# A change to a kernel

A Trainium2 kernel in raw Bass. Each change is traced through the code before it is run; then its result is given, and at the end why.

## The reference

~~~python
import numpy as np
import jax
import jax.numpy as jnp
def _softmax(x, axis=-1):
    return jax.nn.softmax(x, axis=axis)
def _gelu(x):
    return jax.nn.gelu(x, approximate=True)
def _silu(x):
    return jax.nn.silu(x)
def _sigmoid(x):
    return jax.nn.sigmoid(x)
def _layernorm(x, axis=-1, eps=1e-05):
    m = jnp.mean(x, axis=axis, keepdims=True)
    v = jnp.var(x, axis=axis, keepdims=True)
    return (x - m) / jnp.sqrt(v + eps)
def _scatter_add(tgt, idx, src, axis=0):
    return tgt.at[idx].add(src)
def _segment_sum(src, seg, n):
    return jax.ops.segment_sum(src, seg, n)
kernel_name = 'mk_rec_standalone_d1_rec_r8_7e6605'
def setup_inputs(seed: int=0):
    np.random.seed(seed)
    _w = jnp.asarray
    def _rec_inputs():
        import jax
        import jax.numpy as jnp
        _rk = jax.random.key(seed)
        r_emb_inputs = 7.22013e-05 + 1.00017 * jax.random.normal(jax.random.fold_in(_rk, 1), (2048, 16, 256), jnp.float32)
        return r_emb_inputs
    r_emb_inputs = _rec_inputs()
    def _L0_rec_setup():
        import jax, jax.numpy as jnp
        import numpy as np
        NUM_FIELDS = 16
        EMBED = 256
        BATCH = 256
        NUM_PAIRS = NUM_FIELDS * (NUM_FIELDS - 1) // 2
        key = jax.random.key(seed)
        k1, k2, k3 = jax.random.split(key, 3)
        emb_inputs = jax.random.normal(k1, (BATCH, NUM_FIELDS, EMBED), dtype=jnp.float32)
        bound = 1.0 / np.sqrt(NUM_PAIRS)
        weight = jax.random.uniform(k2, (NUM_PAIRS, EMBED, EMBED), dtype=jnp.float32, minval=-bound, maxval=bound)
        bias = jax.random.uniform(k3, (NUM_PAIRS, EMBED), dtype=jnp.float32, minval=-bound, maxval=bound)
        return {'emb_inputs': emb_inputs, 'weight': weight, 'bias': bias}
    _L0_rec_all = _L0_rec_setup()
    _L0_rec_in = {k: v for k, v in _L0_rec_all.items() if k in ('weight', 'bias')}
    del _L0_rec_all
    return {'r_emb_inputs': r_emb_inputs, 'L0_rec_weight': _L0_rec_in['weight'], 'L0_rec_bias': _L0_rec_in['bias']}
def reference(r_emb_inputs, L0_rec_weight, L0_rec_bias):
    import jax
    import jax.numpy as jnp
    def _L0_rec_ref(emb_inputs, weight, bias):
        import jax, jax.numpy as jnp
        import numpy as np
        NUM_FIELDS = 16
        EMBED = 256
        BATCH = 256
        NUM_PAIRS = NUM_FIELDS * (NUM_FIELDS - 1) // 2
        row_idx, col_idx = np.triu_indices(NUM_FIELDS, k=1)
        p = emb_inputs[:, row_idx]
        q = emb_inputs[:, col_idx]
        out = jnp.einsum('bpe,pef->bpf', p, weight) * q + bias
        return out
    y = _L0_rec_ref(r_emb_inputs, L0_rec_weight, L0_rec_bias)
    return y
_drawn_inputs = setup_inputs
def setup_inputs(seed=0):
    import zlib
    import numpy as np
    out = dict(_drawn_inputs(seed))
    spreads = {}
    factors = {}
    for name, (base, spread) in spreads.items():
        noise = np.random.default_rng([zlib.crc32(name.encode()), seed]).standard_normal(out[name].shape)
        drawn = base * np.exp(spread * noise) if base else spread * noise
        out[name] = jnp.asarray(drawn.astype(out[name].dtype))
    for name, factor in factors.items():
        out[name] = (out[name] * factor).astype(out[name].dtype)
    return out
~~~

## The kernel

This version passes the check below. Lines that stand in the diff are not repeated here, as marked.

~~~python
from contextlib import ExitStack
import concourse.bass as bass
from concourse import mybir
F32 = mybir.dt.float32
F32R = mybir.dt.float32r
ALU = mybir.AluOpType
ACTF = mybir.ActivationFunctionType
P = 128
FIELDS = 16
EMBED = 256
BATCH = 2048
PAIRS = FIELDS * (FIELDS - 1) // 2
BLOCKS = 2
COLS = BATCH // BLOCKS
# ... lines 15 to 220 stand in the diff
    from concourse.bass_utils import run_bass_kernel_spmd
# ... lines 222 to 233 stand in the diff
    result = run_bass_kernel_spmd(nc, [arrays], core_ids=[0]).results[0]["out"]
    return np.ascontiguousarray(result.transpose(2, 0, 1))
~~~

## The check

Each version is built for the chip and then run in the instruction-level simulator with its race detector on. The run must end, and the outputs must be finite and agree with the reference within bounds. A version can fail by a data race, a semaphore race, a deadlock, NaN or inf, wrong values, a read of memory that it has not written, or a refusal by the build. The simulator fills memory that was never written with NaN and refuses most reads of bytes that still belong to an earlier tile.

## Change 1, to the kernel above

~~~diff
--- before.py
+++ after.py
@@ -15,206 +15,589 @@
 CHUNKS = EMBED // P
 BANK = 512
 TILES = COLS // BANK
-SLOTS = 4
-STAGES = 6
-WBUFS = 3
+SLOTS = FIELDS - 1
+STAGES = 3
+WARMERS = 20
 HI, LO = 0, 1
+PRODUCTS = ((HI, HI), (HI, LO), (LO, HI))
 ROWS = FIELDS - 1
-WARMERS = 20
+SHORTEST = 5
+A11, A12, A22, A21 = 0, 1, 2, 3
+PLAIN_BLOCK = ((A11, A12), (A21, A22))
+S1, S2, S3, S4 = 3, 4, 5, 6
+T1, T2, T3, T4 = 0, 1, 2, 3
+R1, C11_BANK, P5_BANK = 0, 2, 3
 class Unit:
-    def __init__(self, n, blk, i, j, row):
-        self.n, self.blk, self.i, self.j, self.row = n, blk, i, j, row
+    def __init__(self, n, blk, i, j):
+        self.n, self.blk, self.i, self.j = n, blk, i, j
         self.pair = i * (2 * FIELDS - 1 - i) // 2 + j - i - 1
-        self.first = j == FIELDS - 1
+class Turn:
+    def __init__(self, row, k, plain, strassen):
+        self.row, self.k, self.plain, self.strassen = row, k, plain, strassen
+        self.first = k == 0
+        self.last = False
+        self.after = None
+        self.before = None
+        self.period = None
+    def starts(self):
+        return self.after.strassen if self.after else None
 FIRST_FACTORS = [FIELDS - 3, FIELDS - 2] + list(range(FIELDS - 4, -1, -1))
 START = FIRST_FACTORS[0]
 def row_field(row):
     return FIRST_FACTORS[row % ROWS]
-def all_units():
-    units = []
+def periods(row):
+    pairs = FIELDS - 1 - row_field(row)
+    return (pairs - 1) // 2 if pairs >= SHORTEST else 0
+def all_turns():
+    turns, plain, strassen = [], 0, 0
     for row in range(BLOCKS * ROWS):
-        i = row_field(row)
-        for j in range(FIELDS - 1, i, -1):
-            units.append(Unit(len(units), row // ROWS, i, j, row))
-    return units
-UNITS = all_units()
-FIRST_OF_ROW = [u.n for u in UNITS if u.first]
-LAST_OF_ROW = [n - 1 for n in FIRST_OF_ROW[1:]] + [len(UNITS) - 1]
-LAST_USE = {u.j: u.n for u in UNITS if u.blk == 0}
-SPLIT_AT = {(LAST_OF_ROW if row in (1, ROWS, ROWS + 1) else FIRST_OF_ROW)[row - 1]: row
-            for row in range(1, BLOCKS * ROWS)}
-OUTS = CHUNKS * len(UNITS)
-def pieces(o):
-    if o < OUTS - 1:
-        return [(o, slice(0, COLS))]
-    return [(o + t, slice(BANK * t, BANK * (t + 1))) for t in range(TILES)]
+        blk, i = row // ROWS, row_field(row)
+        seconds = list(range(FIELDS - 1, i, -1))
+        leads = len(seconds) - 2 * periods(row)
+        k = 0
+        while seconds:
+            s = None
+            if k >= leads:
+                s = Unit(strassen, blk, i, seconds.pop(0))
+                strassen += 1
+            turn = Turn(row, k, Unit(plain, blk, i, seconds.pop(0)), s)
+            plain += 1
+            turn.period = k - leads if s else None
+            if turns:
+                turn.before = turns[-1]
+                if k > 0:
+                    turns[-1].after = turn
+            turns.append(turn)
+            k += 1
+        turns[-1].last = True
+    return turns
+TURNS = all_turns()
+PLAIN = [t.plain for t in TURNS]
+STRASSEN = [t.strassen for t in TURNS if t.strassen]
+PLACE = {(u.blk, u.i, u.j): (kind, u.n) for kind, units in (("plain", PLAIN), ("strassen", STRASSEN)) for u in units}
+TROWS = [row for row in range(BLOCKS * ROWS) if periods(row)]
+PREPARE = 3
+END_OF_ROW = {t.row: t for t in TURNS if t.last}
+def slot_of(f):
+    return max(f - 1, 0)
+def late_raw(row):
+    return row % ROWS == 0 or row_field(row) == 0
+def splits_next(turn):
+    row = turn.row + 1
+    if row == BLOCKS * ROWS:
+        return False
+    if not periods(turn.row):
+        return turn.last if row % ROWS == 1 else turn.first
+    return turn.period == (3 if late_raw(row) else 0)
+def finishes_split(turn):
+    return splits_next(turn.before) if turn.period else (splits_next(turn) and turn.strassen is None)
+def next_has_t(turn):
+    return turn.last and turn.row + 1 < BLOCKS * ROWS and periods(turn.row + 1) > 0
 def interaction_kernel(nc, xt, wt, bt, out):
     with ExitStack() as ctx:
         def sbuf(name, shape, dtype):
             return ctx.enter_context(nc.sbuf_tensor(name, shape, dtype))
         def sem(name):
             return ctx.enter_context(nc.semaphore(name))
-        fields = sbuf("fields", [P, FIELDS, CHUNKS, COLS], F32)
+        fields = sbuf("fields", [P, SLOTS, CHUNKS, COLS], F32)
         x_split = sbuf("x_split", [P, 2, 2, CHUNKS, COLS], F32R)
-        w_raw = sbuf("w_raw", [P, WBUFS, CHUNKS, EMBED], F32)
-        w_split = sbuf("w_split", [P, WBUFS, 2, CHUNKS, EMBED], F32R)
+        t_raw = sbuf("t_raw", [P, 2, BANK], F32)
+        t_split = sbuf("t_split", [P, 2, 4, BANK], F32R)
+        w_raw = sbuf("w_raw", [P, 2, 4, P], F32)
+        w_plain = sbuf("w_plain", [P, 2, 2, 4, P], F32R)
+        ws_raw = sbuf("ws_raw", [P, 2, 4, P], F32)
+        s_raw = sbuf("s_raw", [P, 3, P], F32)
+        w_strassen = sbuf("w_strassen", [P, 2, 7, P], F32R)
         biases = sbuf("biases", [P, PAIRS * CHUNKS], F32)
         staged = sbuf("staged", [P, STAGES, COLS], F32)
-        zeros = sbuf("zeros", [P, BANK], F32R)
-        sums = ctx.enter_context(nc.psum_tensor("sums", [P, SLOTS, COLS], F32))
-        field_landed = [sem(f"field_landed_{f}") for f in range(FIELDS)]
+        c11 = sbuf("c11", [P, BANK], F32)
+        c21 = sbuf("c21", [P, BANK], F32)
+        c12 = sbuf("c12", [P, 2, BANK], F32)
+        c22 = sbuf("c22", [P, 2, BANK], F32)
+        sums = ctx.enter_context(nc.psum_tensor("sums", [P, CHUNKS, COLS], F32))
+        parts = ctx.enter_context(nc.psum_tensor("parts", [P, 4, BANK], F32))
+        slot_landed = [sem(f"slot_landed_{f}") for f in range(SLOTS)]
         first_landed = [sem(f"first_landed_{t}") for t in range(TILES)]
-        w_landed = [sem(f"w_landed_{b}") for b in range(WBUFS)]
+        w_landed = [sem(f"w_landed_{b}") for b in range(2)]
+        ws_landed = [sem(f"ws_landed_{b}") for b in range(2)]
         bias_landed = sem("bias_landed")
         zeroed = sem("zeroed")
+        x_hi_ready = sem("x_hi_ready")
+        x_lo_ready = sem("x_lo_ready")
+        t_summed = sem("t_summed")
+        t_hi_ready = sem("t_hi_ready")
+        t_lo_ready = sem("t_lo_ready")
         w_hi_ready = sem("w_hi_ready")
         w_lo_ready = sem("w_lo_ready")
-        x_hi_ready = sem("x_hi_ready")
-        x_lo_ready = sem("x_lo_ready")
-        matmul_done = sem("matmul_done")
+        s_summed = sem("s_summed")
+        a11_hi_ready = sem("a11_hi_ready")
+        a11_lo_ready = sem("a11_lo_ready")
+        a12_hi_ready = sem("a12_hi_ready")
+        a12_lo_ready = sem("a12_lo_ready")
+        s123_hi_ready = sem("s123_hi_ready")
+        s123_lo_ready = sem("s123_lo_ready")
+        s4_hi_ready = sem("s4_hi_ready")
+        s4_lo_ready = sem("s4_lo_ready")
+        plain_done = sem("plain_done")
+        chain_done = sem("chain_done")
+        side_done = sem("side_done")
+        copied = sem("copied")
+        c22_added = sem("c22_added")
+        c12_added = sem("c12_added")
         multiplied = sem("multiplied")
+        s_multiplied = sem("s_multiplied")
         biased = sem("biased")
+        s_biased = sem("s_biased")
         stored = [sem(f"stored_{s}") for s in range(STAGES)]
+        c11_stored = sem("c11_stored")
+        c21_stored = sem("c21_stored")
+        c12_stored = [sem(f"c12_stored_{b}") for b in range(2)]
+        c22_stored = [sem(f"c22_stored_{b}") for b in range(2)]
         x_cols = xt.rearrange("n (c p) b -> p n c b", p=P)
         out_cols = out.rearrange("n (c p) b -> p n c b", p=P)
         def tile(t):
             return slice(BANK * t, BANK * (t + 1))
         def block_cols(blk):
             return slice(COLS * blk, COLS * (blk + 1))
+        def block_tile(blk, t):
+            return slice(COLS * blk + BANK * t, COLS * blk + BANK * (t + 1))
+        def wait_second(engine, u):
+            slot = slot_of(u.j)
+            if u.j == 1:
+                engine.wait_ge(slot_landed[slot], 16 * (3 * u.blk + 3))
+            elif u.j != START:
+                engine.wait_ge(slot_landed[slot], 16 * (u.blk + 1))
+            elif u.blk > 0:
+                engine.wait_ge(slot_landed[slot], 16 * u.blk)
         block = ctx.enter_context(nc.Block())
         @block.sync
         def _(sp):
             def load_weights(n):
-                if n >= WBUFS:
-                    sp.wait_ge(w_lo_ready, n - WBUFS + 1)
-                sp.dma_start(w_raw[:, n % WBUFS], wt[:, UNITS[n].pair]).then_inc(w_landed[n % WBUFS], 16)
+                if n >= 2:
+                    sp.wait_ge(w_lo_ready, n - 1)
+                sp.dma_start(w_raw[:, n % 2], wt[:, PLAIN[n].pair]).then_inc(w_landed[n % 2], 16)
+            def load_strassen_weights(n):
+                if n >= 2:
+                    sp.wait_ge(a12_lo_ready, n - 1)
+                    sp.wait_ge(s4_lo_ready, n - 1)
+                sp.dma_start(ws_raw[:, n % 2], wt[:, STRASSEN[n].pair]).then_inc(ws_landed[n % 2], 16)
             def load_field(blk, f):
-                if blk == 1 and f > 0:
-                    sp.wait_ge(multiplied, CHUNKS * (LAST_USE[f] + 1))
-                if blk == 1 and f == 0:
-                    sp.wait_ge(x_lo_ready, TILES * ROWS)
-                sp.dma_start(fields[:, f], x_cols[:, f, :, block_cols(blk)]).then_inc(field_landed[f], 16)
-            def store(n):
-                u = UNITS[n]
-                for m in range(CHUNKS):
-                    o = CHUNKS * n + m
-                    for piece, cols in pieces(o):
-                        sp.wait_ge(biased, piece + 1)
-                        sp.dma_start(out_cols[:, u.pair, m, block_cols(u.blk)][:, cols], staged[:, o % STAGES, cols]
-                                     ).then_inc(stored[o % STAGES], 16)
+                if blk == 1:
+                    kind, n = PLACE[0, 0, f]
+                    if kind == "plain":
+                        sp.wait_ge(multiplied, CHUNKS * (n + 1))
+                    else:
+                        sp.wait_ge(s_multiplied, 4 * (n + 1))
+                sp.dma_start(fields[:, slot_of(f)], x_cols[:, f, :, block_cols(blk)]
+                             ).then_inc(slot_landed[slot_of(f)], 16)
+            def load_in_turn(row, f):
+                sp.wait_ge(t_summed, 4 * (TROWS.index(row) + 1))
+                sp.dma_start(fields[:, slot_of(f)], x_cols[:, f, :, block_cols(row // ROWS)]
+                             ).then_inc(slot_landed[slot_of(f)], 16)
+            def store_plain(u, m):
+                o = CHUNKS * u.n + m
+                sp.wait_ge(biased, o + 1)
+                sp.dma_start(out_cols[:, u.pair, m, block_cols(u.blk)], staged[:, o % STAGES]
+                             ).then_inc(stored[o % STAGES], 16)
+            def store_early(u):
+                sp.wait_ge(s_biased, 4 * u.n + 1)
+                sp.dma_start(out_cols[:, u.pair, 0, block_tile(u.blk, 0)], c11[:]).then_inc(c11_stored, 16)
+                sp.wait_ge(s_biased, 4 * u.n + 2)
+                sp.dma_start(out_cols[:, u.pair, 1, block_tile(u.blk, 0)], c21[:]).then_inc(c21_stored, 16)
+                sp.wait_ge(s_biased, 4 * u.n + 3)
+                sp.dma_start(out_cols[:, u.pair, 1, block_tile(u.blk, 1)], c22[:, u.n % 2]
+                             ).then_inc(c22_stored[u.n % 2], 16)
+            def store_late(turn):
+                store_plain(turn.plain, 1)
+                u = turn.strassen
+                if u:
+                    sp.wait_ge(s_biased, 4 * u.n + 4)
+                    sp.dma_start(out_cols[:, u.pair, 0, block_tile(u.blk, 1)], c12[:, u.n % 2]
+                                 ).then_inc(c12_stored[u.n % 2], 16)
             load_weights(0)
             for t in range(TILES):
-                sp.dma_start(fields[:, START, :, tile(t)], x_cols[:, START, :, tile(t)]
+                sp.dma_start(fields[:, slot_of(START), :, tile(t)], x_cols[:, START, :, tile(t)]
                              ).then_inc(first_landed[t], 16)
             load_weights(1)
             load_field(0, FIELDS - 1)
             load_field(0, FIELDS - 2)
             sp.dma_start(biases[:], bt).then_inc(bias_landed, 16)
-            load_weights(2)
             load_field(0, FIRST_FACTORS[2])
-            for u in UNITS:
-                n = u.n
-                if u.first and 1 <= u.row % ROWS < ROWS - 2:
-                    load_field(u.blk, row_field(u.row + 2))
-                if n + WBUFS < len(UNITS):
-                    load_weights(n + WBUFS)
-                store(n)
-                if u.blk == 0 and u.i == 0 and u.j >= FIRST_FACTORS[2]:
-                    load_field(1, u.j)
-            for s in range(STAGES):
-                stores = sum(len(pieces(o)) for o in range(s, OUTS, STAGES))
-                sp.wait_ge(stored[s], 16 * stores)
+            for turn in TURNS:
+                row, u, s = turn.row, turn.plain, turn.strassen
+                if u.n + 2 < len(PLAIN):
+                    load_weights(u.n + 2)
+                if turn.before:
+                    store_late(turn.before)
+                if turn is TURNS[1]:
+                    load_strassen_weights(0)
+                    load_strassen_weights(1)
+                if s and s.n + 2 < len(STRASSEN):
+                    load_strassen_weights(s.n + 2)
+                if turn.first and 1 <= row % ROWS < ROWS - 3:
+                    load_field(row // ROWS, row_field(row + 2))
+                if turn.k == 1 and row_field(row) == 1:
+                    load_in_turn(row, 0)
+                if turn.k == 1 and row_field(row) == 0:
+                    load_in_turn(row, 1)
+                store_plain(u, 0)
+                if s:
+                    store_early(s)
+                if row == ROWS - 1 and turn.before.row == row:
+                    for done in (turn.before.strassen, turn.before.plain):
+                        if done and done.j >= FIRST_FACTORS[2]:
+                            load_field(1, done.j)
+            store_late(TURNS[-1])
+            for o in range(STAGES):
+                sp.wait_ge(stored[o], 16 * len(range(o, CHUNKS * len(PLAIN), STAGES)))
+            sp.wait_ge(c11_stored, 16 * len(STRASSEN))
+            sp.wait_ge(c21_stored, 16 * len(STRASSEN))
+            for b in range(2):
+                sp.wait_ge(c12_stored[b], 16 * len(STRASSEN[b::2]))
+                sp.wait_ge(c22_stored[b], 16 * len(STRASSEN[b::2]))
         @block.tensor
         def _(pe):
+            def plain(turn, m, t):
+                u = turn.plain
+                if m == 0 and t == 0:
+                    pe.wait_ge(w_lo_ready, u.n + 1)
+                if t == 0 and u.n > 0:
+                    pe.wait_ge(multiplied, CHUNKS * (u.n - 1) + m + 1)
+                if turn.first and m == 0:
+                    pe.wait_ge(x_lo_ready, TILES * turn.row + t + 1)
+                for c in range(CHUNKS):
+                    for w, x in PRODUCTS:
+                        mm = pe.matmul(sums[:, m, tile(t)], w_plain[:, u.n % 2, w, PLAIN_BLOCK[m][c]],
+                                       x_split[:, turn.row % 2, x, c, tile(t)],
+                                       start=(c == 0 and w == HI and x == HI), stop=(c == CHUNKS - 1 and w == LO))
+                if t == TILES - 1:
+                    mm.then_inc(plain_done, 1)
+            def product(bank, weights, samples, opens, closes, done):
+                for w, x in PRODUCTS:
+                    mm = pe.matmul(parts[:, bank], w_strassen[:, w, weights], samples(x),
+                                   start=(opens and w == HI and x == HI), stop=(closes and w == LO),
+                                   skip_group_check=True)
+                mm.then_inc(done, 1)
+            def t_part(k):
+                return lambda x: t_split[:, x, k]
+            def x_part(row, c, t):
+                return lambda x: x_split[:, row % 2, x, c, tile(t)]
+            def first_product(s, row):
+                pe.wait_ge(a11_lo_ready, s.n + 1)
+                if s.n >= 2:
+                    pe.wait_ge(s_multiplied, 4 * (s.n - 2) + 2)
+                product(R1 + s.n % 2, A11, x_part(row, 0, 0), True, False, chain_done)
             pe.wait_ge(zeroed, 1)
             for _ in range(WARMERS):
-                pe.matmul(sums[:, SLOTS - 1, tile(0)], zeros[:, 0:P], zeros[:], start=True, stop=True)
-            for u in UNITS:
-                pe.wait_ge(w_hi_ready, u.n + 1)
-                pe.wait_ge(w_lo_ready, u.n + 1)
-                for m in range(CHUNKS):
-                    o = CHUNKS * u.n + m
-                    if o >= SLOTS:
-                        pe.wait_ge(multiplied, o - SLOTS + 1)
-                    for t in range(TILES):
-                        if u.first and m == 0:
-                            pe.wait_ge(x_hi_ready, TILES * u.row + t + 1)
-                            pe.wait_ge(x_lo_ready, TILES * u.row + t + 1)
-                        for c in range(CHUNKS):
-                            for w, x in ((HI, HI), (HI, LO), (LO, HI)):
-                                mm = pe.matmul(sums[:, o % SLOTS, tile(t)],
-                                               w_split[:, u.n % WBUFS, w, c, P * m:P * (m + 1)],
-                                               x_split[:, u.row % 2, x, c, tile(t)],
-                                               start=(c == 0 and w == HI and x == HI),
-                                               stop=(c == CHUNKS - 1 and w == LO))
-                        if t == TILES - 1 or len(pieces(o)) > 1:
-                            mm.then_inc(matmul_done, 1)
+                pe.matmul(parts[:, C11_BANK], t_split[:, HI, 0, 0:P], t_split[:, HI, 0], start=True, stop=True)
+            for turn in TURNS:
+                row, s = turn.row, turn.strassen
+                coming = turn.starts()
+                if s is None:
+                    plain(turn, 0, 0)
+                    plain(turn, 0, 1)
+                    plain(turn, 1, 0)
+                    if coming:
+                        first_product(coming, row)
+                    plain(turn, 1, 1)
+                    continue
+                chain = R1 + s.n % 2
+                t_rows = TROWS.index(row)
+                plain(turn, 0, 0)
+                pe.wait_ge(s123_lo_ready, s.n + 1)
+                if turn.period == 0:
+                    pe.wait_ge(t_lo_ready, 4 * t_rows + 1)
+                pe.wait_ge(copied, 3 * s.n + 1)
+                product(chain, S2, t_part(T2), False, False, chain_done)
+                plain(turn, 1, 0)
+                if turn.period == 0:
+                    pe.wait_ge(t_lo_ready, 4 * t_rows + 2)
+                if s.n > 0:
+                    pe.wait_ge(c12_added, s.n)
+                product(P5_BANK, S1, t_part(T1), True, False, side_done)
+                if turn.period == 0:
+                    pe.wait_ge(t_lo_ready, 4 * t_rows + 3)
+                pe.wait_ge(copied, 3 * s.n + 2)
+                product(chain, S3, t_part(T3), False, False, chain_done)
+                plain(turn, 0, 1)
+                pe.wait_ge(a12_lo_ready, s.n + 1)
+                product(C11_BANK, A12, x_part(row, 1, 0), False, True, side_done)
+                if turn.period == 0:
+                    pe.wait_ge(t_lo_ready, 4 * t_rows + 4)
+                pe.wait_ge(copied, 3 * s.n + 3)
+                product(chain, A22, t_part(T4), False, True, chain_done)
+                if coming:
+                    first_product(coming, row)
+                plain(turn, 1, 1)
+                pe.wait_ge(s4_lo_ready, s.n + 1)
+                pe.wait_ge(c22_added, s.n + 1)
+                product(P5_BANK, S4, x_part(row, 1, 1), False, True, side_done)
         @block.scalar
         def _(act):
-            def split_weights(n):
-                act.wait_ge(w_landed[n % WBUFS], 16 * (n // WBUFS + 1))
-                if n >= WBUFS:
-                    act.wait_ge(matmul_done, CHUNKS * (n - WBUFS + 1))
-                nc.scalar.copy(w_split[:, n % WBUFS, HI], w_raw[:, n % WBUFS]).then_inc(w_hi_ready, 1)
-            def split_row(row):
+            def round_weights(n):
+                act.wait_ge(w_landed[n % 2], 16 * (n // 2 + 1))
+                if n >= 2:
+                    act.wait_ge(plain_done, CHUNKS * (n - 1))
+                nc.scalar.copy(w_plain[:, n % 2, HI], w_raw[:, n % 2]).then_inc(w_hi_ready, 1)
+            def round_a11(n):
+                act.wait_ge(ws_landed[n % 2], 16 * (n // 2 + 1))
+                if n > 0:
+                    act.wait_ge(chain_done, 4 * (n - 1) + 1)
+                nc.scalar.copy(w_strassen[:, HI, A11], ws_raw[:, n % 2, A11]).then_inc(a11_hi_ready, 1)
+            def round_a12(n):
+                if n > 0:
+                    act.wait_ge(chain_done, 4 * n)
+                nc.scalar.copy(w_strassen[:, HI, A12:A22 + 1], ws_raw[:, n % 2, A12:A22 + 1]).then_inc(a12_hi_ready, 1)
+            def round_s4(n):
+                act.wait_ge(s_summed, n + 1)
+                if n > 0:
+                    act.wait_ge(side_done, 3 * n)
+                nc.scalar.copy(w_strassen[:, HI, S4], ws_raw[:, n % 2, A21]).then_inc(s4_hi_ready, 1)
+            def round_s123(n):
+                act.wait_ge(s_summed, n + 1)
+                if n > 0:
+                    act.wait_ge(chain_done, 4 * (n - 1) + 3)
+                nc.scalar.copy(w_strassen[:, HI, S1:S3 + 1], s_raw[:]).then_inc(s123_hi_ready, 1)
+            def round_row(row, t):
                 blk, i = row // ROWS, row_field(row)
                 if row >= 2:
-                    act.wait_ge(matmul_done, CHUNKS * (LAST_OF_ROW[row - 2] + 1))
-                if row > 0:
-                    act.wait_ge(field_landed[i], 16 * (blk + 1) if i != START else 16)
-                for t in range(TILES):
-                    if row == 0:
-                        act.wait_ge(first_landed[t], 16)
-                    nc.scalar.copy(x_split[:, row % 2, HI, :, tile(t)], fields[:, i, :, tile(t)]
-                                   ).then_inc(x_hi_ready, 1)
-            split_weights(0)
-            split_row(0)
-            split_weights(1)
+                    before = END_OF_ROW[row - 2]
+                    act.wait_ge(plain_done, CHUNKS * (before.plain.n + 1))
+                    if before.strassen:
+                        act.wait_ge(side_done, 3 * (before.strassen.n + 1))
+                if row == 0:
+                    act.wait_ge(first_landed[t], 16)
+                elif i in (0, 1):
+                    act.wait_ge(slot_landed[0], 16 * (3 * blk + 2 - i))
+                else:
+                    act.wait_ge(slot_landed[slot_of(i)], 16 * (blk + 1) if i != START else 16 * blk)
+                nc.scalar.copy(x_split[:, row % 2, HI, :, tile(t)], fields[:, slot_of(i), :, tile(t)]
+                               ).then_inc(x_hi_ready, 1)
+            def round_t(row, k):
+                n = TROWS.index(row)
+                act.wait_ge(t_summed, 4 * n + {T1: 1, T2: 2, T4: 3, T3: 4}[k])
+                if n > 0:
+                    s = END_OF_ROW[TROWS[n - 1]].strassen.n
+                    if k == T1:
+                        act.wait_ge(side_done, 3 * s + 1)
+                    else:
+                        act.wait_ge(chain_done, 4 * s + {T2: 2, T3: 3, T4: 4}[k])
+                nc.scalar.copy(t_split[:, HI, k], t_raw[:, 0 if k in (T1, T4) else 1]).then_inc(t_hi_ready, 1)
+            def copy_p1(s):
+                act.wait_ge(chain_done, 4 * s.n + 1)
+                if s.n > 0:
+                    act.wait_ge(s_multiplied, 4 * (s.n - 1) + 1)
+                nc.scalar.copy(parts[:, C11_BANK], parts[:, R1 + s.n % 2]).then_inc(copied, 1)
+            def copy_u2(s):
+                act.wait_ge(chain_done, 4 * s.n + 2)
+                if s.n >= 2:
+                    act.wait_ge(c12_stored[s.n % 2], 16 * (s.n // 2))
+                nc.scalar.copy(c12[:, s.n % 2], parts[:, R1 + s.n % 2]).then_inc(copied, 1)
+            def copy_u3(s):
+                act.wait_ge(chain_done, 4 * s.n + 3)
+                if s.n >= 2:
+                    act.wait_ge(c22_stored[s.n % 2], 16 * (s.n // 2))
+                nc.scalar.copy(c22[:, s.n % 2], parts[:, R1 + s.n % 2]).then_inc(copied, 1)
+            def add_bias(s, part, m, tile_of):
+                act.wait_ge(s_multiplied, 4 * s.n + part)
+                column = CHUNKS * s.pair + m
+                nc.scalar.activation(tile_of, tile_of, ACTF.Identity, bias=biases[:, column:column + 1]
+                                     ).then_inc(s_biased, 1)
+            round_weights(0)
+            round_row(0, 0)
+            round_row(0, 1)
+            round_weights(1)
             act.wait_ge(bias_landed, 16)
-            for u in UNITS:
-                if u.n + 2 < len(UNITS):
-                    split_weights(u.n + 2)
-                if u.n in SPLIT_AT:
-                    split_row(SPLIT_AT[u.n])
-                for m in range(CHUNKS):
-                    o = CHUNKS * u.n + m
-                    column = CHUNKS * u.pair + m
-                    for piece, cols in pieces(o):
-                        act.wait_ge(multiplied, piece + 1)
-                        nc.scalar.activation(staged[:, o % STAGES, cols], staged[:, o % STAGES, cols], ACTF.Identity,
-                                             bias=biases[:, column:column + 1]).then_inc(biased, 1)
+            for turn in TURNS:
+                u, s = turn.plain, turn.strassen
+                coming = turn.starts()
+                if s is None:
+                    if u.n > 0 and u.n + 1 < len(PLAIN):
+                        round_weights(u.n + 1)
+                    if splits_next(turn):
+                        round_row(turn.row + 1, 0)
+                        round_row(turn.row + 1, 1)
+                    if turn is TURNS[PREPARE]:
+                        round_a11(0)
+                        round_s123(0)
+                    if coming:
+                        copy_p1(coming)
+                    if turn.first and periods(turn.row):
+                        round_t(turn.row, T3)
+                        round_t(turn.row, T4)
+                    if next_has_t(turn):
+                        round_t(turn.row + 1, T2)
+                        round_t(turn.row + 1, T1)
+                    continue
+                copy_u2(s)
+                if turn.period > 0:
+                    add_bias(turn.before.strassen, 4, 0, c12[:, (s.n - 1) % 2])
+                if splits_next(turn):
+                    round_row(turn.row + 1, 0)
+                if s.n + 1 < len(STRASSEN):
+                    round_a11(s.n + 1)
+                round_a12(s.n)
+                round_s4(s.n)
+                if next_has_t(turn):
+                    round_t(turn.row + 1, T2)
+                copy_u3(s)
+                if next_has_t(turn):
+                    round_t(turn.row + 1, T1)
+                if splits_next(turn):
+                    round_row(turn.row + 1, 1)
+                if s.n + 1 < len(STRASSEN):
+                    round_s123(s.n + 1)
+                if u.n + 1 < len(PLAIN):
+                    round_weights(u.n + 1)
+                if coming:
+                    copy_p1(coming)
+                add_bias(s, 1, 0, c11[:])
+                add_bias(s, 2, 1, c21[:])
+                add_bias(s, 3, 1, c22[:, s.n % 2])
+                if turn.last:
+                    add_bias(s, 4, 0, c12[:, s.n % 2])
+        @block.gpsimd
+        def _(pool):
+            def low_weights(n):
+                pool.wait_ge(w_hi_ready, n + 1)
+                nc.gpsimd.tensor_tensor(w_plain[:, n % 2, LO], w_raw[:, n % 2],
+                                        w_plain[:, n % 2, HI].bitcast(F32), ALU.subtract).then_inc(w_lo_ready, 1)
+            def sum_weights(n):
+                raw = ws_raw[:, n % 2]
+                pool.wait_ge(ws_landed[n % 2], 16 * (n // 2 + 1))
+                nc.gpsimd.tensor_tensor(s_raw[:, 0], ws_raw[:, n % 2, A21], ws_raw[:, n % 2, A22], ALU.add)
+                nc.gpsimd.tensor_tensor(s_raw[:, 1], s_raw[:, 0], ws_raw[:, n % 2, A11], ALU.subtract)
+                nc.gpsimd.tensor_tensor(s_raw[:, 2], ws_raw[:, n % 2, A11], ws_raw[:, n % 2, A21], ALU.subtract)
+                nc.gpsimd.tensor_tensor(ws_raw[:, n % 2, A21], ws_raw[:, n % 2, A12], s_raw[:, 1], ALU.subtract
+                                        ).then_inc(s_summed, 1)
+            def low_a11(n):
+                pool.wait_ge(a11_hi_ready, n + 1)
+                nc.gpsimd.tensor_tensor(w_strassen[:, LO, A11], ws_raw[:, n % 2, A11],
+                                        w_strassen[:, HI, A11].bitcast(F32), ALU.subtract).then_inc(a11_lo_ready, 1)
+            def low_a12(n):
+                pool.wait_ge(a12_hi_ready, n + 1)
+                nc.gpsimd.tensor_tensor(w_strassen[:, LO, A12:A22 + 1], ws_raw[:, n % 2, A12:A22 + 1],
+                                        w_strassen[:, HI, A12:A22 + 1].bitcast(F32), ALU.subtract
+                                        ).then_inc(a12_lo_ready, 1)
+            def low_s4(n):
+                pool.wait_ge(s4_hi_ready, n + 1)
+                nc.gpsimd.tensor_tensor(w_strassen[:, LO, S4], ws_raw[:, n % 2, A21],
+                                        w_strassen[:, HI, S4].bitcast(F32), ALU.subtract).then_inc(s4_lo_ready, 1)
+            def low_s123(n):
+                pool.wait_ge(s123_hi_ready, n + 1)
+                nc.gpsimd.tensor_tensor(w_strassen[:, LO, S1:S3 + 1], s_raw[:],
+                                        w_strassen[:, HI, S1:S3 + 1].bitcast(F32), ALU.subtract
+                                        ).then_inc(s123_lo_ready, 1)
+            def add_bias(u, m):
+                o = CHUNKS * u.n + m
+                column = CHUNKS * u.pair + m
+                pool.wait_ge(multiplied, o + 1)
+                nc.gpsimd.tensor_scalar(staged[:, o % STAGES], staged[:, o % STAGES], 1.0,
+                                        biases[:, column:column + 1], ALU.mult, ALU.add).then_inc(biased, 1)
+            low_weights(0)
+            low_weights(1)
+            pool.wait_ge(bias_landed, 16)
+            for turn in TURNS:
+                u, s = turn.plain, turn.strassen
+                if turn is TURNS[PREPARE]:
+                    sum_weights(0)
+                    low_a11(0)
+                    low_s123(0)
+                if s:
+                    if s.n + 1 < len(STRASSEN):
+                        sum_weights(s.n + 1)
+                        low_a11(s.n + 1)
+                    low_a12(s.n)
+                    low_s4(s.n)
+                    if s.n + 1 < len(STRASSEN):
+                        low_s123(s.n + 1)
+                if u.n > 0 and u.n + 1 < len(PLAIN):
+                    low_weights(u.n + 1)
+                add_bias(u, 0)
+                add_bias(u, 1)
         @block.vector
         def _(dve):
-            def split_weights(n):
-                dve.wait_ge(w_hi_ready, n + 1)
-                nc.vector.tensor_tensor(w_split[:, n % WBUFS, LO], w_raw[:, n % WBUFS],
-                                        w_split[:, n % WBUFS, HI].bitcast(F32), ALU.subtract
-                                        ).then_inc(w_lo_ready, 1)
-            def split_row(row):
+            def low_row(row, t):
                 i = row_field(row)
-                for t in range(TILES):
-                    dve.wait_ge(x_hi_ready, TILES * row + t + 1)
-                    nc.vector.tensor_tensor(x_split[:, row % 2, LO, :, tile(t)], fields[:, i, :, tile(t)],
-                                            x_split[:, row % 2, HI, :, tile(t)].bitcast(F32), ALU.subtract
-                                            ).then_inc(x_lo_ready, 1)
-            nc.vector.memset(zeros[:].bitcast(F32), 0.0).then_inc(zeroed, 1)
-            split_weights(0)
-            split_row(0)
-            split_weights(1)
-            for u in UNITS:
-                if u.n + 2 < len(UNITS):
-                    split_weights(u.n + 2)
-                if u.n in SPLIT_AT:
-                    split_row(SPLIT_AT[u.n])
-                dve.wait_ge(field_landed[u.j], 16 * (u.blk + 1) if u.j != START else 16 * u.blk)
-                for m in range(CHUNKS):
-                    o = CHUNKS * u.n + m
-                    if o >= STAGES:
-                        dve.wait_ge(stored[o % STAGES], 16 * (o // STAGES))
-                    for piece, cols in pieces(o):
-                        dve.wait_ge(matmul_done, piece + 1)
-                        nc.vector.tensor_tensor(staged[:, o % STAGES, cols], sums[:, o % SLOTS, cols],
-                                                fields[:, u.j, m, cols], ALU.mult).then_inc(multiplied, 1)
+                dve.wait_ge(x_hi_ready, TILES * row + t + 1)
+                nc.vector.tensor_tensor(x_split[:, row % 2, LO, :, tile(t)], fields[:, slot_of(i), :, tile(t)],
+                                        x_split[:, row % 2, HI, :, tile(t)].bitcast(F32), ALU.subtract
+                                        ).then_inc(x_lo_ready, 1)
+            def low_t(row, k):
+                dve.wait_ge(t_hi_ready, 4 * TROWS.index(row) + {T2: 1, T1: 2, T3: 3, T4: 4}[k])
+                nc.vector.tensor_tensor(t_split[:, LO, k], t_raw[:, 0 if k in (T1, T4) else 1],
+                                        t_split[:, HI, k].bitcast(F32), ALU.subtract).then_inc(t_lo_ready, 1)
+            def sum_t1_t2(row):
+                slot = slot_of(row_field(row))
+                dve.wait_ge(x_hi_ready, TILES * (row + 1))
+                nc.vector.tensor_tensor(t_raw[:, 0], fields[:, slot, 0, tile(1)], fields[:, slot, 0, tile(0)],
+                                        ALU.subtract).then_inc(t_summed, 1)
+                nc.vector.tensor_tensor(t_raw[:, 1], fields[:, slot, 1, tile(1)], t_raw[:, 0], ALU.subtract
+                                        ).then_inc(t_summed, 1)
+            def sum_t4_t3(row):
+                slot = slot_of(row_field(row))
+                nc.vector.tensor_tensor(t_raw[:, 0], fields[:, slot, 1, tile(0)], t_raw[:, 1], ALU.subtract
+                                        ).then_inc(t_summed, 1)
+                nc.vector.tensor_tensor(t_raw[:, 1], fields[:, slot, 1, tile(1)], fields[:, slot, 0, tile(1)],
+                                        ALU.subtract).then_inc(t_summed, 1)
+            def multiply(u, m):
+                o = CHUNKS * u.n + m
+                if o >= STAGES:
+                    dve.wait_ge(stored[o % STAGES], 16 * (o // STAGES))
+                dve.wait_ge(plain_done, o + 1)
+                nc.vector.tensor_tensor(staged[:, o % STAGES], sums[:, m], fields[:, slot_of(u.j), m], ALU.mult
+                                        ).then_inc(multiplied, 1)
+            def second(u, m, t):
+                return fields[:, slot_of(u.j), m, tile(t)]
+            nc.vector.memset(t_split[:, HI, 0].bitcast(F32), 0.0).then_inc(zeroed, 1)
+            low_row(0, 0)
+            low_row(0, 1)
+            for turn in TURNS:
+                u, s = turn.plain, turn.strassen
+                if next_has_t(turn):
+                    if s is None and splits_next(turn):
+                        low_row(turn.row + 1, 0)
+                    sum_t1_t2(turn.row + 1)
+                elif splits_next(turn):
+                    low_row(turn.row + 1, 0)
+                if finishes_split(turn):
+                    low_row(turn.row + 1, 1)
+                if next_has_t(turn):
+                    low_t(turn.row + 1, T2)
+                if s:
+                    dve.wait_ge(copied, 3 * s.n + 3)
+                    dve.wait_ge(side_done, 3 * s.n + 1)
+                    nc.vector.tensor_tensor(c22[:, s.n % 2], parts[:, P5_BANK], c22[:, s.n % 2], ALU.add
+                                            ).then_inc(c22_added, 1)
+                wait_second(dve, u)
+                multiply(u, 0)
+                if s:
+                    wait_second(dve, s)
+                    if s.n > 0:
+                        dve.wait_ge(c11_stored, 16 * s.n)
+                    dve.wait_ge(side_done, 3 * s.n + 2)
+                    nc.vector.tensor_tensor(c11[:], parts[:, C11_BANK], second(s, 0, 0), ALU.mult
+                                            ).then_inc(s_multiplied, 1)
+                    if s.n > 0:
+                        dve.wait_ge(c21_stored, 16 * s.n)
+                    dve.wait_ge(chain_done, 4 * s.n + 4)
+                    nc.vector.tensor_tensor(c21[:], parts[:, R1 + s.n % 2], second(s, 1, 0), ALU.mult
+                                            ).then_inc(s_multiplied, 1)
+                    nc.vector.tensor_tensor(c22[:, s.n % 2], c22[:, s.n % 2], second(s, 1, 1), ALU.mult
+                                            ).then_inc(s_multiplied, 1)
+                if turn.first and periods(turn.row):
+                    low_t(turn.row, T1)
+                    sum_t4_t3(turn.row)
+                multiply(u, 1)
+                if s:
+                    dve.wait_ge(side_done, 3 * s.n + 3)
+                    nc.vector.tensor_tensor(c12[:, s.n % 2], parts[:, P5_BANK], c12[:, s.n % 2], ALU.add
+                                            ).then_inc(c12_added, 1)
+                    nc.vector.tensor_tensor(c12[:, s.n % 2], c12[:, s.n % 2], second(s, 0, 1), ALU.mult
+                                            ).then_inc(s_multiplied, 1)
+                if turn.first and periods(turn.row):
+                    low_t(turn.row, T3)
+                    low_t(turn.row, T4)
 def kernel(r_emb_inputs, L0_rec_weight, L0_rec_bias):
     import numpy as np
     import concourse.bacc as bacc
@@ -222,12 +605,14 @@
     x = np.asarray(r_emb_inputs)
     w = np.asarray(L0_rec_weight)
     b = np.asarray(L0_rec_bias)
+    blocks = w.reshape(PAIRS, CHUNKS, P, CHUNKS, P)
     arrays = {
         "xt": np.ascontiguousarray(x.transpose(1, 2, 0)),
-        "wt": np.ascontiguousarray(w.reshape(PAIRS, CHUNKS, P, EMBED).transpose(2, 0, 1, 3)),
+        "wt": np.ascontiguousarray(np.stack([blocks[:, 0, :, 0], blocks[:, 1, :, 0], blocks[:, 1, :, 1],
+                                             blocks[:, 0, :, 1]], axis=2).transpose(1, 0, 2, 3)),
         "bt": np.ascontiguousarray(b.reshape(PAIRS * CHUNKS, P).T),
     }
-    nc = bacc.Bacc("TRN2", target_bir_lowering=False, num_devices=1)
+    nc = bacc.Bacc("TRN2", target_bir_lowering=False, num_devices=1, dynamic_dma_scratch_size=1024)
     aps = [nc.dram_tensor(name, a.shape, F32, kind="ExternalInput").ap() for name, a in arrays.items()]
     out = nc.dram_tensor("out", (PAIRS, EMBED, BATCH), F32, kind="ExternalOutput").ap()
     interaction_kernel(nc, *aps, out)
~~~

### Trace

1. Hunks in order.
   - Constants: `SLOTS` becomes 15 field slots, `STAGES` becomes 3, and `PRODUCTS` and the block names are new.
   - `Unit`/`Turn` and the schedule: plain pairs are mixed with Strassen-Winograd pairs.
   - Buffers: `fields` has 15 slots, and `t_raw`, `t_split`, `ws_raw`, `s_raw`, `w_strassen`, `c11`, `c21`, `c12`, `c22` are new. PSUM has `sums` (4 banks) and `parts` (4 banks). About 58 semaphores.
   - Queues: SP, PE, ACT and DVE are rewritten. Pool now does low weights, sums and plain biases.
   - Host: `wt` is packed as four blocks, and `dynamic_dma_scratch_size=1024`.

2. Space, in bytes per partition. fields 122880, x_split 32768, t_raw 4096, t_split 16384, w_raw 4096, w_plain 8192, ws_raw 4096, s_raw 1536, w_strassen 7168, biases 960, staged 12288, c11 and c21 4096, c12 and c22 8192. The sum is 226752. Active SBUF is 224 KiB = 229376, leaving 2624; a scratch of 1024 leaves 1600. PSUM is 8 KiB + 8 KiB = 16 KiB, exactly eight banks. Both fit if the scratch argument counts bytes per partition.

3. Is the algebra right? The stack order gives A11, A12 (c=1, m=0), A22, A21 (c=0, m=1), matching `PLAIN_BLOCK`. Pool makes S1=A21+A22, S2=S1-A11, S3=A11-A21, S4=A12-S2. DVE makes T1=B12-B11, T2=B22-T1, T4=B21-T2, T3=B22-B12. The chain is P1, +S2T2 (U2), +S3T3 (U3), +A22T4 (C21, the sign being folded into T4). C22=U3+P5, C12=U2+P5+S4·B22, C11=P1+A12·B21. Output positions and bias columns agree.

4. Does C11 accumulate? ACT writes P1 into bank 2, then `product(C11_BANK, A12, ..., False, True, ...)` has no start. By the Trainium skill's PSUM page, ACT writes leave the written bits alone, and a matmul without the first flag adds where the bit is set. The warmers wrote all 512 columns and 128 partitions of that bank with `start=True`; nothing restarts it later. The bits stay set, so the add is correct.

5. PSUM turns.
   - Chain bank `R1 + s.n % 2`: each add waits `copied` 3n+1, 3n+2, 3n+3. Reuse waits `s_multiplied` 4(n-2)+2, the c21 read.
   - P5 bank: S4 waits `c22_added`, and the next S1 waits `c12_added`.
   - C11: `copy_p1` waits `s_multiplied` 4(n-1)+1.
   - `sums`: at t=0 the wait is `multiplied` 2(n-1)+m+1.

   Counter orders match: chain P1, S2, S3, A22; side S1, A12, S4; copied P1, U2, U3. No bank has two unordered engines.

6. Weight buffers. `load_weights(n)` waits `w_lo_ready` n-1, so unit n-2 is finished with raw data. `round_weights(n)` waits `plain_done` 2(n-1). For Strassen, a raw reload waits both `a12_lo_ready` and `s4_lo_ready`. HI blocks wait chain 4(n-1)+1, 4n, 4(n-1)+3 and side 3n, each after the last PE read. LO writes follow the HI semaphores. `s_raw` for n+1 is written after Pool's own `low_s123(n)`, which waited for ACT.

7. T buffers. `t_summed` goes T1, T2, T4, T3, and `t_hi_ready` goes T2, T1, T3, T4; both lookup tables agree. T4 overwrites `t_raw[:, 0]` after `low_t(row, T1)` waited for ACT's read. T3 overwrites `t_raw[:, 1]` after the T2 read. The first `round_t(T1)` overwrites the warmers' zeros; its `t_summed` wait follows DVE multiplies that waited for PE, closing that hazard.

8. Fields. Row order is 13, 14, 12, ..., 0. Slot 0 takes field 1, field 0, field 1 per block: counts 16, 32, 48, then 64, 80, 96, matching `3 * blk + 2 - i` and `3 * blk + 3`. `load_in_turn` waits for all four T sums, after every DVE and ACT read of the old field. In row 14 field 1 is the plain second of the last turn (2,1), after its reload at k=1. START has count 16 only in block 1, as both waits expect. Block 1's `load_field` loads wait for that field's own multiply in row 14 through `PLACE`.

9. Deadlock, first trips. Turns 0-1 are row 0, turn 2 is row 1, turn 3 is row 2 and `PREPARE`. Strassen weights load at turn 1, so turn 3's sums can run. The first Strassen turn is row 4, k=1 (five pairs, two periods). Its P1 is issued in k=0 and copied there; T3 and T4 are summed between that turn's two multiplies.

10. Deadlock, Strassen turn n. PE S2 lets ACT run `copy_u2`, a11(n+1), a12, s4; Pool follows in the same order; PE S3 lets `copy_u3` run; then A12 and A22. Pool's `low_s123(n+1)` comes after the a12 and s4 that PE needs. DVE's waits before the C22 add need only S1 and U3. `copy_p1(coming)` needs c11 multiplied, which does not need it back. Staged writes need o-3: (n-2, m=1) or (n-1, m=0), both stored by the previous SP turn.

11. Could a row's last turn hold T2 before its x split exists? Splits come at period 0, or 3 before a late row. The shortest Strassen row has last period 1. Row 13 splits at 3 and ends at 5; row 14 splits at 3 and ends at 6. The split always comes in an earlier turn, so `sum_t1_t2` can proceed. The ending also closes: `store_late(TURNS[-1])`, then final counts for 146 plain and 94 Strassen pairs.

12. Same-engine dependencies. On DVE, `t_raw[:, 0]` is read by the next instruction and `c12` is multiplied right after its add, with no wait; on Pool `s_raw[:, 1]` reads `s_raw[:, 0]`. For Pool the operands lie on the same partitions, thus the same Q7 core, which runs its shares in order. For DVE the Vector page of the Trainium skill warns that its drain does not make a read after a write safe on silicon: the tail columns read stale in a close case. Here each reader streams from column 0 over 512 fp32 columns, far behind the writer's start, but no semaphore stands between. Whether the detector treats one engine's stream as ordered cannot be read from these lines; this stays open as a possible B.

13. Operands. Pool touches SBUF only. DVE takes at most one PSUM tensor per instruction. F32R outputs are written by copies or subtracts, and PSUM writes are 4 bytes wide.

14. Weighing. No cross-engine hole, miscount or cycle was found. The riskiest access is the immediate DVE read of `c12` or `t_raw`; only DVE's in-order stream covers it. The start-less C11 add is closed by the warmers' `start=True`. The forecast is a pass, with a data race on same-engine reads as the main alternative.

Verdict before the run: it passes the check (chance of passing: 75 in 100).

### Result

The version failed with a data race.

~~~text
RaceCondition: Single-core race (core 0)
READ(s_raw) without proper synchronization with prior op WRITE(s_raw) which is Pool instruction #16, but this READ is only synchronized with Pool instructions through #11.
Prior Instruction I-12604 :  PL TensorTensor wait:S[ws_landed_0]>=16 out=[dt.float32@s_raw_set:[[384, 128], [1, 128]]] in=[dt.float32@ws_raw_set+384:[[1024, 128], [1, 128]], dt.float32@ws_raw_set+256:[[1024, 128], [1, 128]]] op=AluOpType.add 
Current Instruction I-12605 :  PL TensorTensor out=[dt.float32@s_raw_set+128:[[384, 128], [1, 128]]] in=[dt.float32@s_raw_set:[[384, 128], [1, 128]], dt.float32@ws_raw_set:[[1024, 128], [1, 128]]] op=AluOpType.subtract 
~~~

## Trying a fix

Step 12 named this access, then excused it by core order. I-12604, Pool #16, writes `s_raw[:, 0]` without an increment; I-12605 reads it while synchronized only through #11. The detector wants a completion wait even within Pool, so the step's `c12` and `t_raw` accesses need one too.

~~~diff
--- before.py
+++ after.py
@@ -130,4 +130,5 @@
         w_hi_ready = sem("w_hi_ready")
         w_lo_ready = sem("w_lo_ready")
+        s_stepped = sem("s_stepped")
         s_summed = sem("s_summed")
         a11_hi_ready = sem("a11_hi_ready")
@@ -466,7 +467,14 @@
                 raw = ws_raw[:, n % 2]
                 pool.wait_ge(ws_landed[n % 2], 16 * (n // 2 + 1))
-                nc.gpsimd.tensor_tensor(s_raw[:, 0], ws_raw[:, n % 2, A21], ws_raw[:, n % 2, A22], ALU.add)
-                nc.gpsimd.tensor_tensor(s_raw[:, 1], s_raw[:, 0], ws_raw[:, n % 2, A11], ALU.subtract)
-                nc.gpsimd.tensor_tensor(s_raw[:, 2], ws_raw[:, n % 2, A11], ws_raw[:, n % 2, A21], ALU.subtract)
+                if n > 0:
+                    pool.wait_ge(s123_lo_ready, n)
+                nc.gpsimd.tensor_tensor(s_raw[:, 0], ws_raw[:, n % 2, A21], ws_raw[:, n % 2, A22], ALU.add
+                                        ).then_inc(s_stepped, 1)
+                pool.wait_ge(s_stepped, 3 * n + 1)
+                nc.gpsimd.tensor_tensor(s_raw[:, 1], s_raw[:, 0], ws_raw[:, n % 2, A11], ALU.subtract
+                                        ).then_inc(s_stepped, 1)
+                nc.gpsimd.tensor_tensor(s_raw[:, 2], ws_raw[:, n % 2, A11], ws_raw[:, n % 2, A21], ALU.subtract
+                                        ).then_inc(s_stepped, 1)
+                pool.wait_ge(s_stepped, 3 * n + 3)
                 nc.gpsimd.tensor_tensor(ws_raw[:, n % 2, A21], ws_raw[:, n % 2, A12], s_raw[:, 1], ALU.subtract
                                         ).then_inc(s_summed, 1)
@@ -533,10 +541,13 @@
                 nc.vector.tensor_tensor(t_raw[:, 0], fields[:, slot, 0, tile(1)], fields[:, slot, 0, tile(0)],
                                         ALU.subtract).then_inc(t_summed, 1)
+                dve.wait_ge(t_summed, 4 * TROWS.index(row) + 1)
                 nc.vector.tensor_tensor(t_raw[:, 1], fields[:, slot, 1, tile(1)], t_raw[:, 0], ALU.subtract
                                         ).then_inc(t_summed, 1)
             def sum_t4_t3(row):
                 slot = slot_of(row_field(row))
+                dve.wait_ge(t_lo_ready, 4 * TROWS.index(row) + 2)
                 nc.vector.tensor_tensor(t_raw[:, 0], fields[:, slot, 1, tile(0)], t_raw[:, 1], ALU.subtract
                                         ).then_inc(t_summed, 1)
+                dve.wait_ge(t_summed, 4 * TROWS.index(row) + 3)
                 nc.vector.tensor_tensor(t_raw[:, 1], fields[:, slot, 1, tile(1)], fields[:, slot, 0, tile(1)],
                                         ALU.subtract).then_inc(t_summed, 1)
@@ -584,4 +595,5 @@
                     nc.vector.tensor_tensor(c21[:], parts[:, R1 + s.n % 2], second(s, 1, 0), ALU.mult
                                             ).then_inc(s_multiplied, 1)
+                    dve.wait_ge(c22_added, s.n + 1)
                     nc.vector.tensor_tensor(c22[:, s.n % 2], c22[:, s.n % 2], second(s, 1, 1), ALU.mult
                                             ).then_inc(s_multiplied, 1)
@@ -594,4 +606,5 @@
                     nc.vector.tensor_tensor(c12[:, s.n % 2], parts[:, P5_BANK], c12[:, s.n % 2], ALU.add
                                             ).then_inc(c12_added, 1)
+                    dve.wait_ge(c12_added, s.n + 1)
                     nc.vector.tensor_tensor(c12[:, s.n % 2], c12[:, s.n % 2], second(s, 0, 1), ALU.mult
                                             ).then_inc(s_multiplied, 1)
~~~

`s_stepped` rises by three per `sum_weights`, so the waits 3n+1 and 3n+3 order both `s_raw` reads and the overwrite of A21. Waits on `t_summed`, `t_lo_ready`, `c22_added` and `c12_added` close the same slip on DVE, and `s123_lo_ready` guards the reuse of `s_raw`. Every new wait names an earlier increment of its own engine, so none adds a cycle. One more semaphore fits; a cross-engine fault hidden later in the run is the remaining risk. Chance of passing: 80 in 100.

The patched version passed the check.

The run confirms that the added order satisfies the check; it was not run on a chip. The patch cures the fault: the new waits carry completion from each producer to its consumer. No run tested the Vector hunks, the `s123_lo_ready` wait or the A21 overwrite order alone, so the need for each is not proven.

## Why change 1 failed

The rule comes from the message: the detector does not take program order on Pool as completion; here no semaphore wait carried it. Before the change Pool ran no compute, and Vector's inputs came from DMA, ACT or PE behind semaphores.

Harm on a chip is unclear: both operands use the same partitions, so the same Q7 core, and the Trainium skill's GPSIMD page describes stale reads of partitions that a different core wrote.

The trace in hindsight. Step 12 excused the Pool pair with "the same Q7 core, which runs its shares in order". That argues about the chip, while the check asks for ordering that the detector can see. The step did leave open whether the detector takes one engine's stream as ordered, but the verdict was still a pass. The only increment in `sum_weights` stood on the fourth operation, so no wait inside it could order the two reads of `s_raw` after their writes. The step also missed the last subtract's read of `s_raw[:, 1]` and its overwrite of A21, which the first and third operations read.

Step 6 leaned on Pool's program order too: "`s_raw` for n+1 is written after Pool's own `low_s123(n)`". Step 7 did the same on Vector: it ordered the overwrites of `t_raw` after ACT's reads, but left Vector's own reads in `low_t` and in the T4 subtract to program order. The patched version adds `t_lo_ready` and `t_summed` waits there.

Step 14 rightly named a same-engine data race as the main alternative, but it put the risk on Vector, not on Pool where the race was reported, and let "only DVE's in-order stream covers it" stand. Step 12 had already noted that Vector's drain does not make a same-engine read after a write safe. The patched version also waits on `c22_added` before the `c22` multiply, a pair that step 12 did not list and that the c11 and c21 multiplies separate. Whether the Vector pairs would have been reported was not run.

To carry over. When a change adds a chain of raw Bass instructions on one engine that pass data through SBUF, check that each consumer stands behind an explicit drain of that engine or waits, directly or through another engine, on an increment that comes only once the producer has completed. On Pool, sharing the queue and the Q7 core did not satisfy this race detector.
